# A change to a kernel

A Trainium2 kernel in raw Bass. Each change is traced through the code before it is run; then its result is given, and at the end why.

## The inputs

From the reference program:

~~~python
kernel_name = 'mk_xattn_ffn_d1_seqx_r4_c09d8c'
~~~

The reference program's inputs, by name, type and shape:

~~~text
x: float32 [8, 100, 256]
ctx_1024: float32 [8, 361, 256]
L0_ffn_ln1_g: float32 [256]
L0_ffn_ln1_b: float32 [256]
L0_ffn_attn_w: float32 [256, 256]
L0_ffn_ln2_g: float32 [256]
L0_ffn_ln2_b: float32 [256]
L0_ffn_gate_w: float32 [8, 256]
L0_ffn_gate_proj: float32 [8, 1024, 256]
L0_ffn_up_proj: float32 [8, 1024, 256]
L0_ffn_down_proj: float32 [8, 256, 1024]
~~~

## The kernel

This version passes the check below. Parts that the changes do not touch are left out, as marked.

~~~python
from contextlib import ExitStack
import concourse.bass as bass
from concourse import mybir
# ... lines 4 to 9 stand in the diff
NB = 8
J = 100
NI = 361
H = 256
HC = H // 128
F = 1024
FC = F // 128
NE = 8
BR = 25
KB = 16
CB = 5
NC = 3
CR = CB * BR
LAST = NI - (NC - 1) * CR
W = J + NC * CB - 1
END_K, END_R = (NI - 1) // BR, (NI - 1) % BR
G = 4
# ... lines 27 to 32 stand in the diff
        def sb(name, shape, dt=F32):
            return stack.enter_context(nc.sbuf_tensor(name, shape, dt))
        def sem(name):
            return stack.enter_context(nc.semaphore(name))
# ... lines 37 to 42 stand in the diff
        shared = sb("shared", [128, HC * NB * NC * CR])
        trail = sb("trail", [128, W + 1, 2 * BR + 1], BF16)
        stage = sb("stage", [128, NC, NB, J])
        ctxn = sb("ctxn", [128, NC, NB, H])
        xs = sb("xs", [128, NB, H])
        xn = sb("xn", [128, NB, H])
        xT = sb("xT", [128, HC, NB, J])
        attn_w = sb("attn_w", [128, HC, H])
        gate_w = sb("gate_w", [128, HC, NE])
        ln_w = sb("ln_w", [128, 4, HC])
        ident = sb("ident", [128, 128])
        sel = sb("sel", [NB, NB, CR])
        seed = sb("seed", [128, 2 * BR], BF16)
        first = sb("first", [128, 2])
        bn6 = sb("bn6", [128, NB, 6])
        mv = sb("mv", [128, NB, 2])
        std = sb("std", [128, NB])
        rstd = sb("rstd", [128, NB])
        sq = sb("sq", [128, H])
        aa = sb("aa", [128, NC, NB])
        bb = sb("bb", [128, NB])
        bbT = sb("bbT", [NB, J])
        eps = sb("eps", [128, 1])
        best = sb("best", [128, 2, BR])
        step_in = sb("step_in", [128, 2, 2 * BR], BF16)
        top = sb("top", [128, NB, 8])
        logit = sb("logit", [128, NB, NE])
        topi = sb("topi", [128, NB, 8], U32)
# ... lines 71 to 81 stand in the diff
        assert 2 * NA <= half.shape[1]
# ... lines 83 to 90 stand in the diff
        s_small = sem("small_loaded")
        s_w = [sem(f"expert_loaded{i}") for i in range(RING)]
        s_pool = sem("constants_ready")
        s_v = sem("vector_step")
        s_var = sem("variances_ready")
        s_std = sem("std_ready")
        s_norm = sem("normed_ready")
        s_tr = sem("transposed")
        s_trc = sem("transposed_copied")
        s_bb = sem("column_norms_ready")
        s_aa = sem("row_norms_ready")
        s_bbp = sem("column_norms_turned")
        s_bbT = sem("column_norms_copied")
        s_dot = sem("products_ready")
        s_sqd = sem("squares_ready")
        s_dist = sem("distances_ready")
        s_skew = [sem(f"distances_skewed{c}") for c in range(NC)]
        s_rows = [sem(f"distance_rows_stored{c}") for c in range(NC)]
        s_prow = [sem(f"path_rows_stored{c}") for c in range(NC)]
        s_back = sem("path_steps")
        s_path = sem("path_copied")
        s_unskew = [sem(f"path_staged{c}") for c in range(NC)]
        s_exp = sem("expanded")
        s_x2 = sem("residual_added")
        s_y = sem("second_norm")
        s_z = sem("third_norm")
        s_att = sem("attn_ready")
# ... lines 118 to 123 stand in the diff
        s_silu = sem("silu_ready")
        s_hid = sem("hidden_ready")
# ... lines 126 to 136 stand in the diff
            sp.dma_start(ctxT[:, :, :, 0:NI], ctx_t).then_inc(s_ct, 16)
            for c in range(NC):
                n = CR if c < NC - 1 else LAST
                sp.dma_start(ctxn[0:n, c, :, :], ctx_n[c * CR:c * CR + n, :, :]).then_inc(s_cn, 16)
            sp.dma_start(attn_w[:, :, :], attn_t).then_inc(s_small, 16)
            sp.dma_start(gate_w[:, :, :], gate_t).then_inc(s_small, 16)
            sp.dma_start(ln_w[:, :, :], ln).then_inc(s_small, 16)
            sp.wait_ge(s_pool, 1)
            for c in range(NC):
                sp.wait_ge(s_dist, 2 * (c + 1))
                sp.dma_start(rows_out[c * CR:(c + 1) * CR, :, :], stage[0:CR, c, :, :]).then_inc(s_rows[c], 16)
            for c in range(NC):
                sp.wait_ge(s_rows[c], 16)
                for k in range(c * CB, (c + 1) * CB):
                    sp.dma_start(big[k:128:KB, :, k:k + J],
                                 rows_out[k * BR:(k + 1) * BR, :, :].rearrange("r b j -> b r j")
                                 ).then_inc(s_skew[c], 16)
            def load_expert(e):
                r = weights[:, e % RING, :]
                n = HC * F
                sp.dma_start(r[:, 0:n], gate_proj[e]).then_inc(s_w[e % RING], 16)
                sp.dma_start(r[:, n:2 * n], up_proj[e]).then_inc(s_w[e % RING], 16)
                sp.dma_start(r[:, 2 * n:3 * n], down_proj[e]).then_inc(s_w[e % RING], 16)
            for e in range(RING):
                load_expert(e)
            sp.wait_ge(s_path, NC)
            for k in range(NC * CB):
                sp.dma_start(rows_back[k * BR:(k + 1) * BR, :, :].rearrange("r b j -> b r j"),
                             big[k:128:KB, :, k:k + J]).then_inc(s_prow[k // CB], 16)
# ... lines 166 to 178 stand in the diff
            pool.memset(ident[:, :], 0.0).then_inc(s_pool, 1)
            pool.memset(sel[:, :, :], 1.0).then_inc(s_pool, 1)
            pool.wait_ge(s_pool, 3)
            pool.affine_select(out=ident[:, :], in_=ident[:, :], compare_op=ALU.not_equal, fill=1.0,
                               base=0, pattern=[[-1, 128]], channel_multiplier=1).then_inc(s_pool, 1)
            pool.affine_select(out=sel[:, :, :], in_=sel[:, :, :], compare_op=ALU.is_equal, fill=0.0,
                               base=0, pattern=[[-1, NB], [0, CR]], channel_multiplier=1).then_inc(s_pool, 1)
            pool.memset(ctxT[:, :, :, NI:NC * CR], 0.0).then_inc(s_pool, 1)
            pool.memset(aa[:, :, :], 0.0).then_inc(s_pool, 1)
            pool.memset(eps[:, :], EPS).then_inc(s_pool, 1)
            pool.memset(cost[:, 0, :], BIG).then_inc(s_pool, 1)
# ... lines 190 to 201 stand in the diff
            act.wait_ge(s_pool, POOL_EARLY)
            for c in range(NC):
                n = CR if c < NC - 1 else LAST
                for b in range(NB):
                    if c + b:
                        act.wait_ge(s_aa, c * NB + b)
                    nc.scalar.activation(sq[0:n, :], ctxn[0:n, c, b, :], ACT.Square,
                                         accum_out=aa[0:n, c, b:b + 1]).then_inc(s_aa, 1)
            act.wait_ge(s_var, 1)
            nc.scalar.activation(std[0:J, :], mv[0:J, :, 1], ACT.Sqrt, bias=eps[0:J, :]).then_inc(s_std, 1)
            for b in range(NB):
                act.wait_ge(s_norm, b + 1)
                act.wait_ge(s_aa, NC * NB + b)
                nc.scalar.activation(sq[0:J, :], xn[0:J, b, :], ACT.Square,
                                     accum_out=bb[0:J, b:b + 1]).then_inc(s_aa, 1)
            for c in range(HC):
                for h in range(2):
                    act.wait_ge(s_tr, 2 * c + h + 1)
                    nc.scalar.activation(xT[:, c, G * h:G * h + G, :],
                                         bank[2 * c + h][:, 0:G * J].rearrange("p (b j) -> p b j", b=G),
                                         ACT.Copy, scale=-2.0).then_inc(s_trc, 1)
            for n in range(2 * NC):
                act.wait_ge(s_sqd, G * (n + 1))
                c, h = n // 2, n % 2
                v = stage[0:CR, c, G * h:G * h + G, :]
                nc.scalar.activation(v, v, ACT.Sqrt).then_inc(s_dist, 1)
            for n in range(NC):
                s0, s1 = W * (NC - 1 - n) // NC, W * (NC - n) // NC
                act.wait_ge(s_back, W - s0)
                nc.scalar.activation(big[:, :, s0:s1].rearrange("p r w -> p w r"),
                                     trail[:, s0:s1, 2:2 * BR + 1:2][:, :, ::-1],
                                     ACT.Copy).then_inc(s_path, 1)
            for n in range(3):
                for g in range(2):
                    act.wait_ge(s_var, 2 + 2 * n + g)
                    nc.scalar.activation(std[0:J, G * g:G * g + G], mv[0:J, G * g:G * g + G, 1],
                                         ACT.Sqrt, bias=eps[0:J, :]).then_inc(s_std, 1)
                if n == 1:
                    act.wait_ge(s_small, 48)
                if n >= 1:
                    for b in range(NB):
                        act.wait_ge(s_tr, 4 + (n - 1) * NB + b + 1)
                        if n == 2:
                            act.wait_ge(s_att, NB)
                        for c in range(HC):
                            last = nc.scalar.activation(xT[:, c, b, :], bank[2 + b % 2][:, c * J:(c + 1) * J],
                                                        ACT.Identity, scale=ln_w[:, 2 * n - 2, c:c + 1],
                                                        bias=ln_w[:, 2 * n - 1, c:c + 1])
# ... lines 250 to 273 stand in the diff
            def link(ins):
                done[0] += 1
                ins.then_inc(s_v, 1)
                dve.wait_ge(s_v, done[0])
            def stats(g0, g1):
                for b in range(g0, g1):
                    last = nc.vector.bn_stats(out=bn6[0:J, b, :], in_=xs_of[b])
                link(last)
                for b in range(g0, g1):
                    last = nc.vector.bn_aggr(out=mv[0:J, b, :], in_=bn6[0:J, b, :])
                last.then_inc(s_var, 1)
            dve.wait_ge(s_x, 16)
            xs_of = [xs[0:J, b, :] for b in range(NB)]
            stats(0, NB)
            dve.wait_ge(s_std, 1)
            dve.wait_ge(s_var, 1)
            link(nc.vector.reciprocal(rstd[0:J, :], std[0:J, :]))
            for b in range(NB):
                nc.vector.tensor_scalar(xn[0:J, b, :], xs[0:J, b, :], mv[0:J, b, 0:1], rstd[0:J, b:b + 1],
                                        ALU.subtract, ALU.mult).then_inc(s_norm, 1)
            dve.wait_ge(s_bbp, 1)
            nc.vector.tensor_copy(bbT[:, :], bank[4][0:NB, 0:J]).then_inc(s_bbT, 1)
            dve.wait_ge(s_aa, NC * NB)
            for n in range(2 * NC):
                dve.wait_ge(s_dot, n + 1)
                c, h = n // 2, n % 2
                for b in range(G * h, G * h + G):
                    nc.vector.tensor_scalar(stage[0:CR, c, b, :], bank[D_BANK[n]][0:CR, (b % G) * J:(b % G + 1) * J],
                                            aa[0:CR, c, b:b + 1], 0.0, ALU.add, ALU.max).then_inc(s_sqd, 1)
            dve.wait_ge(s_pool, POOL_EARLY)
            nc.vector.memset(seed[:, :], 0.0)
            nc.vector.tensor_reduce(first[:, 0:1], ident[:, 0:128:KB], AX_X, ALU.add)
            link(nc.vector.tensor_reduce(first[:, 1:2], ident[:, END_K:128:KB], AX_X, ALU.add))
            nc.vector.tensor_scalar(cost[:, 0, 0:1], first[:, 0:1], -BIG, BIG, ALU.mult, ALU.add)
            at = 2 * (BR - 1 - END_R) + 1
            link(nc.vector.tensor_copy(seed[:, at:at + 1], first[:, 1:2]))
            for s in range(W):
                if s % CB == 0 and s // CB < NC:
                    dve.wait_ge(s_skew[s // CB], 16 * CB)
                nc.vector.stream_shuffle(cost[:, s + 1, 0:1], cost[:, s, BR:BR + 1],
                                         [(p & 16) | ((p - 1) & 15) for p in range(32)]).then_inc(s_v, 1)
                nc.vector.tensor_tensor(best[:, s % 2, :], cost[:, s, 0:BR], cost[:, s, 1:BR + 1], ALU.min).then_inc(s_v, 1)
                done[0] += 2
                dve.wait_ge(s_v, done[0])
                link(nc.vector.tensor_tensor_scan(cost[:, s + 1, 1:BR + 1], best[:, s % 2, :], big[:, :, s],
                                                  cost[:, s + 1, 0:1], ALU.min, ALU.add))
            dve.wait_ge(s_pool, POOL_ALL)
            up_c, dg_c, lf_c = cost[:, 1:W + 1, 0:BR], cost[:, 0:W, 0:BR], cost[:, 0:W, 1:BR + 1]
# ... lines 322 to 324 left out
            least = big[:, :, :].rearrange("p r w -> p (r w)").rearrange("p (w r) -> p w r", r=BR)
            link(nc.vector.tensor_tensor(least, up_c, lf_c, ALU.min))
            nc.vector.tensor_tensor(up_o, up_c, lf_c, ALU.is_le)
            link(nc.vector.tensor_tensor(dg_o, dg_c, least, ALU.is_le))
            link(nc.vector.tensor_tensor(up_o, dg_o, up_o, ALU.is_lt))
            link(nc.vector.tensor_tensor(lf_o, dg_o, up_o, ALU.is_equal))
            down = [(p & 16) | min((p & 15) + 1, 15) for p in range(32)]
            for m in (ups, goes):
                link(nc.vector.stream_shuffle(m[:, 0:W - 1, 0, 0], m[:, 1:W, BR, 0], down))
            step0 = step_in[:, 0, :]
            link(nc.vector.tensor_copy(step0, seed[:, :]))
            for s in reversed(range(W)):
                if s < W - 1:
                    nc.vector.stream_shuffle(trail[:, s, 0:1], trail[:, s + 1, 2 * BR:2 * BR + 1], down).then_inc(s_v, 1)
                    t = trail[:, s + 1, 0:2]
                    pair = bass.AP(tensor=t.tensor, offset=t.offset, ap=[list(t.ap[0]), [2, BR], [2, 2]])
                    nc.vector.tensor_tensor(step0.rearrange("p (r t) -> p r t", t=2), pair,
                                            goes[:, s + 1, 0:BR, :], ALU.mult).then_inc(s_v, 1)
                    done[0] += 2
                    dve.wait_ge(s_v, done[0])
                nc.vector.tensor_tensor_scan(trail[:, s, 1:2 * BR + 1],
                                             ups[:, s, 0:BR, :].rearrange("p r t -> p (r t)"), step0,
                                             trail[:, s, 0:1], ALU.mult, ALU.add).then_inc(s_back, 1)
                dve.wait_ge(s_back, W - s)
            for b in range(NB):
                dve.wait_ge(s_exp, b + 1)
                nc.vector.tensor_tensor(xs[0:J, b, :], xs[0:J, b, :], bank[b % 2][0:J, 0:H], ALU.add).then_inc(s_x2, 1)
            srcs = [xs, xn, xn]
            for n in range(3):
                if n == 2:
                    for b in range(NB):
                        dve.wait_ge(s_att, b + 1)
                        dve.wait_ge(s_y, b + 1)
                        nc.vector.tensor_tensor(hs[0:J, b, :], xn[0:J, b, :], bank[4 + b % 2][0:J, 0:H],
                                                ALU.add).then_inc(s_h, 1)
                src = [xs, xn, hs][n]
                dst = [xn, zs, zs][n]
                up = [s_y, s_z, s_t][n]
                got = [s_x2, s_y, s_h][n]
                xs_of = [src[0:J, b, :] for b in range(NB)]
                dve.wait_ge(got, NB)
                if n:
                    dve.wait_ge([None, s_y, s_z][n], NB)
                for g in range(2):
                    stats(G * g, G * g + G)
                    dve.wait_ge(s_std, 2 + 2 * n + g)
                    dve.wait_ge(s_var, 2 + 2 * n + g)
                    link(nc.vector.reciprocal(rstd[0:J, G * g:G * g + G], std[0:J, G * g:G * g + G]))
# ... lines 373 to 383 stand in the diff
                last = nc.vector.max(out=top[0:J, b, :], in_=logit[0:J, b, :])
            link(last)
# ... lines 386 to 416 stand in the diff
            for c in range(HC):
                for h in range(2):
                    for b in range(G * h, G * h + G):
                        pe.wait_ge(s_norm, b + 1)
                        last = nc.tensor.transpose(bank[2 * c + h][:, (b % G) * J:(b % G + 1) * J],
                                                   xn[0:J, b, c * 128:(c + 1) * 128], ident[0:J, 0:J])
                    last.then_inc(s_tr, 1)
            pe.wait_ge(s_aa, NC * NB + NB)
            nc.tensor.transpose(bank[4][0:NB, 0:J], bb[0:J, :], ident[0:J, 0:J]).then_inc(s_bbp, 1)
            pe.wait_ge(s_bbT, 1)
            pe.wait_ge(s_ct, 16)
            pe.wait_ge(s_trc, 4)
            for n in range(2 * NC):
                c, h = n // 2, n % 2
                for b in range(G * h, G * h + G):
                    o = bank[D_BANK[n]][0:CR, (b % G) * J:(b % G + 1) * J]
                    for kc in range(HC):
                        nc.tensor.matmul(o, ctxT[:, kc, b, c * CR:(c + 1) * CR], xT[:, kc, b, :],
                                         start=(kc == 0), stop=False)
                    last = nc.tensor.matmul(o, sel[:, b, :], bbT[:, :], start=False, stop=True)
                last.then_inc(s_dot, 1)
            for c in range(NC):
                pe.wait_ge(s_unskew[c], 16)
            for b in range(NB):
                if b >= 2:
                    pe.wait_ge(s_x2, b - 1)
                for c in range(NC):
                    n = CR if c < NC - 1 else LAST
                    last = nc.tensor.matmul(bank[b % 2][0:J, 0:H], stage[0:n, c, b, :], ctxn[0:n, c, b, :],
                                            start=(c == 0), stop=(c == NC - 1))
                last.then_inc(s_exp, 1)
            def turn(n, src_sem):
                for b in range(NB):
                    pe.wait_ge(src_sem, b + 1)
                    if b >= 2:
                        pe.wait_ge(s_trc, 4 + n * NB + b - 1)
                    for c in range(HC):
                        last = nc.tensor.transpose(bank[2 + b % 2][:, c * J:(c + 1) * J],
                                                   zs[0:J, b, c * 128:(c + 1) * 128], ident[0:J, 0:J])
                    last.then_inc(s_tr, 1)
            turn(0, s_z)
            pe.wait_ge(s_small, 48)
            for b in range(NB):
                pe.wait_ge(s_trc, 4 + b + 1)
                if b >= 2:
                    pe.wait_ge(s_h, b - 1)
                for c in range(HC):
                    last = nc.tensor.matmul(bank[4 + b % 2][0:J, 0:H], xT[:, c, b, :], attn_w[:, c, :],
                                            start=(c == 0), stop=(c == HC - 1))
                last.then_inc(s_att, 1)
            turn(1, s_t)
            for b in range(NB):
                pe.wait_ge(s_trc, 4 + NB + b + 1)
                for c in range(HC):
# ... lines 471 to 519 stand in the diff
    import concourse.bacc as bacc
    from concourse.bass_utils import run_bass_kernel_spmd
    def by_partition(a, axis):
        a = np.moveaxis(np.asarray(a), axis, 0)
        return np.moveaxis(a.reshape((a.shape[0] // 128, 128) + a.shape[1:]), 0, 1)
    ctx = np.asarray(ctx_1024)
    ln = np.stack([np.asarray(v) for v in (L0_ffn_ln1_g, L0_ffn_ln1_b, L0_ffn_ln2_g, L0_ffn_ln2_b)])
    laid = {
        "x": np.asarray(x).transpose(1, 0, 2),
        "ctx_t": by_partition(ctx, 2),
        "ctx_n": ctx.transpose(1, 0, 2),
        "ln": by_partition(ln, 1).transpose(0, 2, 1),
        "attn_t": by_partition(L0_ffn_attn_w, 1),
        "gate_t": by_partition(L0_ffn_gate_w, 1),
        "gate_proj": np.stack([by_partition(w, 1) for w in np.asarray(L0_ffn_gate_proj)]).reshape(NE, 128, HC * F),
        "up_proj": np.stack([by_partition(w, 1) for w in np.asarray(L0_ffn_up_proj)]).reshape(NE, 128, HC * F),
        "down_proj": np.stack([by_partition(w, 1) for w in np.asarray(L0_ffn_down_proj)]).reshape(NE, 128, FC * H),
    }
    nc = bacc.Bacc("TRN2", target_bir_lowering=False, num_devices=1)
    arrays, args = {}, []
# ... lines 540 to 546 stand in the diff
~~~

## The check

Each version is built for the chip and then run in the instruction-level simulator with its race detector on. The run must end, and the outputs must be finite and agree with the reference within bounds. A version can fail by a data race, a semaphore race, a deadlock, NaN or inf, wrong values, a read of memory that it has not written, or a refusal by the build. The simulator fills memory that was never written with NaN and refuses most reads of bytes that still belong to an earlier tile.

## Change 1, to the kernel above

~~~diff
--- before.py
+++ after.py
@@ -4,6 +4,7 @@
 F32 = mybir.dt.float32
 BF16 = mybir.dt.bfloat16
 U32 = mybir.dt.uint32
+I32 = mybir.dt.int32
 ALU = mybir.AluOpType
 ACT = mybir.ActivationFunctionType
 AX_X = mybir.AxisListType.X
@@ -27,6 +28,12 @@
 BIG = 1e30
 EPS = 1e-5
 RING = 3
+TOP = 2
+ST = 128
+NT = (TOP * NB * J + NE * (ST - 1)) // ST
+MT = -(-NB * J // ST)
+ROW = H + 4
+ID, W2, WD, E1 = H, H + 1, H + 2, H + 3
 EW = 3 * HC * F
 def align_and_route(nc, x, ctx_t, ctx_n, ln, attn_t, gate_t, gate_proj, up_proj, down_proj, out):
     with ExitStack() as stack:
@@ -37,6 +44,7 @@
         bank = [stack.enter_context(nc.psum_tensor(f"bank{i}", [128, 512], F32)) for i in range(8)]
         rows_out = nc.dram_tensor("distance_rows", (NC * CR, NB, J), F32, kind="Internal").ap()
         rows_back = nc.dram_tensor("path_rows", (NC * CR, NB, J), F32, kind="Internal").ap()
+        routed = nc.dram_tensor("routed_rows", (NT * ST, ROW), F32, kind="Internal").ap()
         weights = sb("weights", [128, RING, EW])
         big = sb("big", [128, BR, W])
         cost = sb("cost", [128, W + 1, BR + 1])
@@ -71,11 +79,39 @@
         topf = sb("topf", [128, NB, 2])
         tops = sb("tops", [128, NB, 2])
         iota_e = sb("iota_e", [128, NE])
-        comb = sb("comb", [128, NB, NE])
-        comb2 = sb("comb2", [128, NB, NE])
-        act_g = sb("act_g", [128, 2, 512])
-        hid = sb("hid", [128, 2, 512])
-        hidT = sb("hidT", [128, 2, 4, J])
+        picked = sb("picked", [128, TOP, NB, NE])
+        chosen = sb("chosen", [128, NB, NE], BF16)
+        before = sb("before", [128, ST], BF16)
+        ones = sb("ones", [128, 128], BF16)
+        count = sb("count", [128, NE])
+        steps = sb("steps", [128, MT])
+        more = sb("more", [128, NE, MT])
+        tiles = sb("tiles", [128, NE])
+        zero8 = sb("zero8", [128, NE])
+        ends = sb("ends", [128, NE])
+        base = sb("base", [128, NE])
+        place = sb("place", [128, NB, NE])
+        hit = sb("hit", [128, TOP, NB, NE])
+        placef = sb("placef", [128, TOP, NB])
+        slot = sb("slot", [128, TOP, NB], U32)
+        tile_no = sb("tile_no", [128, NT])
+        passed = sb("passed", [128, NT, NE])
+        tile_e = sb("tile_e", [128, NT])
+        wrap = sb("wrap", [128, 2, NT])
+        tile_w = sb("tile_w", [128, NT])
+        table = sb("table", [1, 2, NT], I32)
+        ends_i = sb("ends_i", [1, NE], I32)
+        blank = sb("blank", [128, ROW])
+        slot_w = sb("slot_w", [128, NT])
+        flat = cost[:, :, :].rearrange("p s r -> p (s r)")
+        act_g = flat[:, 0:1024].rearrange("p (q f) -> p q f", q=2)
+        hid = flat[:, 1024:2048].rearrange("p (q f) -> p q f", q=2)
+        row_in = flat[:, 2048:2560].rearrange("p (q h) -> p q h", q=2)
+        flat = big[:, :, :].rearrange("p r w -> p (r w)")
+        hidT = flat[:, 0:1024].rearrange("p (q f s) -> p q f s", q=2, f=4)
+        tT = flat[:, 1024:1536].rearrange("p (q c s) -> p q c s", q=2, c=HC)
+        scaled = flat[:, 1536:2048].rearrange("p (q h) -> p q h", q=2)
+        token = sb("token", [128, 2], U32)
         ctxT = shared[:, :].rearrange("p (c b r) -> p c b r", c=HC, b=NB)
         half = shared[:, :].bitcast(BF16)
         NA = (W + 1) * (BR + 1) * 2
@@ -83,8 +119,10 @@
         ups = half[:, 0:NA].rearrange("p (s r t) -> p s r t", s=W + 1, t=2)
         goes = half[:, NA:2 * NA].rearrange("p (s r t) -> p s r t", s=W + 1, t=2)
         spare = ctxn[:, :, :, :].rearrange("p c b h -> p (c b h)")
-        zs = spare[:, 0:NB * H].rearrange("p (b h) -> p b h", b=NB)
-        hs = spare[:, NB * H:2 * NB * H].rearrange("p (b h) -> p b h", b=NB)
+        zs = spare[:, 0:NB * ROW].rearrange("p (b h) -> p b h", b=NB)
+        hs = spare[:, NB * ROW:NB * (ROW + H)].rearrange("p (b h) -> p b h", b=NB)
+        rows = shared[:, 0:NT * ROW].rearrange("p (t h) -> p t h", t=NT)
+        wflat = weights[:, :, :].rearrange("p r n -> p (r n)")
         s_x = sem("x_loaded")
         s_ct = sem("ctx_t_loaded")
         s_cn = sem("ctx_n_loaded")
@@ -118,6 +156,7 @@
         s_h = sem("h_ready")
         s_t = sem("t_ready")
         s_log = sem("logits_ready")
+        s_sum = sem("x_plus_h_ready")
         s_dif = sem("gate_difference")
         s_sig = sem("gate_weights")
         s_gu = sem("gate_up_ready")
@@ -126,11 +165,25 @@
         s_ht = sem("hidden_turned")
         s_htc = sem("hidden_copied")
         s_down = sem("down_ready")
-        s_acc = sem("expert_added")
-        s_out = sem("stored")
+        s_o = sem("tile_scaled")
+        s_rin = sem("tile_rows_copied")
+        s_in = sem("tile_inputs_ready")
+        s_in_t = sem("tile_inputs_turned")
+        s_ready = sem("experts_ready")
+        s_blank = sem("routed_rows_cleared")
+        s_rank = sem("ranks_ready")
+        s_pick = sem("choices_for_ranks")
+        s_slot = sem("slots_ready")
+        s_table = sem("tables_ready")
+        s_scat = sem("rows_routed")
+        s_load = [sem(f"routed_rows_loaded{i}") for i in range(NT // 4)]
+        s_tiles = sem("tiles_on_chip")
+        s_init = sem("output_started")
+        s_added = sem("tile_added")
         block = stack.enter_context(nc.Block())
+        POOL_EARLY = 11
+        POOL_ALL = POOL_EARLY + 11
         D_BANK = [5, 6, 7, 0, 1, 2]
-        ITEMS = [(e, b) for e in range(NE) for b in range(NB)]
         @block.sync
         def _(sp):
             sp.dma_start(xs[0:J, :, :], x).then_inc(s_x, 16)
@@ -166,13 +219,26 @@
             for c in range(NC):
                 sp.wait_ge(s_prow[c], 16 * CB)
                 sp.dma_start(stage[0:CR, c, :, :], rows_back[c * CR:(c + 1) * CR, :, :]).then_inc(s_unskew[c], 16)
+            for e in range(RING):
+                sp.wait_ge(s_w[e], 48)
+                sp.sem_inc(s_ready, 1)
+            sp.wait_ge(s_sum, 1)
+            sp.dma_start(out[0:NB * J, :].rearrange("(b j) h -> j b h", b=NB), xs[0:J, :, :]).then_inc(s_init, 16)
+            sp.wait_ge(s_scat, 16 * TOP * NB)
+            for i in range(NT // 4):
+                sp.dma_start(rows[:, 4 * i:4 * i + 4, :],
+                             routed[4 * i * ST:4 * (i + 1) * ST, :].rearrange("(t p) h -> p t h", p=ST)
+                             ).then_inc(s_load[i], 16)
+            for i in range(NT // 4):
+                sp.wait_ge(s_load[i], 16)
+                sp.sem_inc(s_tiles, 4)
+            sp.wait_ge(s_table, 1)
             for e in range(RING, NE):
-                sp.wait_ge(s_down, NB * (e - RING + 1))
+                last_tile = sp.value_load(ends_i[0:1, e - RING:e - RING + 1], min_val=0, max_val=NT)
+                sp.wait_ge(s_down, last_tile * 2)
                 load_expert(e)
-            for b in range(NB):
-                sp.wait_ge(s_acc, NB * (NE - 1) + b + 1)
-                sp.dma_start(out[:, b, :], xs[0:J, b, :]).then_inc(s_out, 16)
-            sp.wait_ge(s_out, 16 * NB)
+                sp.wait_ge(s_w[e % RING], 48 * (e // RING + 1))
+                sp.sem_inc(s_ready, 1)
         @block.gpsimd
         def _(pool):
             pool.memset(big[:, :, :], BIG).then_inc(s_pool, 1)
@@ -190,12 +256,45 @@
             pool.memset(trail[:, :, :], 0.0).then_inc(s_pool, 1)
             pool.iota(iota_e[:, :], pattern=[[1, NE]], base=0, channel_multiplier=0,
                       allow_small_or_imprecise_dtypes=True).then_inc(s_pool, 1)
+            pool.iota(steps[:, :], pattern=[[ST, MT]], base=0, channel_multiplier=0,
+                      allow_small_or_imprecise_dtypes=True).then_inc(s_pool, 1)
+            pool.iota(tile_no[:, :], pattern=[[1, NT]], base=0, channel_multiplier=0,
+                      allow_small_or_imprecise_dtypes=True).then_inc(s_pool, 1)
+            pool.memset(zero8[:, :], 0.0).then_inc(s_pool, 1)
+            pool.memset(ones[:, :], 1.0).then_inc(s_pool, 1)
+            pool.memset(before[:, :], 1.0).then_inc(s_pool, 1)
+            pool.memset(blank[:, :], 0.0).then_inc(s_pool, 1)
+            pool.wait_ge(s_pool, POOL_EARLY + 6)
+            pool.affine_select(out=before[:, :], in_=before[:, :], compare_op=ALU.is_gt, fill=0.0,
+                               base=0, pattern=[[1, ST]], channel_multiplier=-1).then_inc(s_pool, 1)
+            pool.iota(blank[:, ID:ID + 1], pattern=[[0, 1]], base=NB * J, channel_multiplier=1,
+                      allow_small_or_imprecise_dtypes=True).then_inc(s_pool, 1)
+            pool.wait_ge(s_pool, POOL_EARLY + 8)
+            for t in range(NT):
+                pool.dma_start(routed[t * ST:(t + 1) * ST, :], blank[:, :]).then_inc(s_blank, 16)
             pool.wait_ge(s_dot, 6)
             pool.memset(ups[:, :, :, 0], 0.0).then_inc(s_pool, 1)
             pool.memset(ups[:, :, :, 1], 1.0).then_inc(s_pool, 1)
             pool.memset(goes[:, :, :, :], 0.0).then_inc(s_pool, 1)
-        POOL_EARLY = 11
-        POOL_ALL = POOL_EARLY + 3
+            pool.wait_ge(s_exp, NB)
+            pool.iota(zs[:, :, ID], pattern=[[J, NB]], base=0, channel_multiplier=1,
+                      allow_small_or_imprecise_dtypes=True).then_inc(s_pool, 1)
+            pool.wait_ge(s_pool, POOL_ALL + 1)
+            pool.wait_ge(s_blank, 16 * NT)
+            pool.wait_ge(s_slot, 1)
+            for b in range(NB):
+                for k in range(TOP):
+                    pool.indirect_dma_start(routed[:, :], bass.IndirectOffsetOnAxis(ap=slot[0:J, k, b:b + 1], axis=0),
+                                            zs[0:J, b, :], None).then_inc(s_scat, 16)
+            pool.wait_ge(s_init, 16)
+            for t in range(NT):
+                p = t % 2
+                pool.wait_ge(s_o, t + 1)
+                if t:
+                    pool.wait_ge(s_added, 16 * t)
+                pool.indirect_dma_start(out[:, :], bass.IndirectOffsetOnAxis(ap=token[:, p:p + 1], axis=0),
+                                        scaled[:, p, :], None, compute_op=ALU.add).then_inc(s_added, 16)
+            pool.wait_ge(s_added, 16 * NT)
         @block.scalar
         def _(act):
             act.wait_ge(s_cn, 16 * NC)
@@ -250,24 +349,38 @@
                         last.then_inc(s_trc, 1)
             act.wait_ge(s_dif, 1)
             nc.scalar.activation(tops[0:J, :, :], tops[0:J, :, :], ACT.Sigmoid).then_inc(s_sig, 1)
-            for n in range(2 * len(ITEMS)):
-                q = n % 2
+            def silu(n, q):
                 act.wait_ge(s_gu, n + 1)
-                if n >= 2:
+                if not isinstance(n, int) or n >= 2:
                     act.wait_ge(s_hid, n - 1)
-                nc.scalar.activation(act_g[0:J, q, :], bank[q][0:J, :], ACT.Silu).then_inc(s_silu, 1)
-                if n >= 1:
-                    m = n - 1
-                    act.wait_ge(s_ht, m + 1)
-                    if m >= 2:
-                        act.wait_ge(s_down, (m - 2) // 2 + 1)
-                    nc.scalar.activation(hidT[:, m % 2, :, :], bank[4 + m % 2][:, 0:4 * J].rearrange("p (f j) -> p f j", f=4),
-                                         ACT.Copy).then_inc(s_htc, 1)
-            m = 2 * len(ITEMS) - 1
-            act.wait_ge(s_ht, m + 1)
-            act.wait_ge(s_down, (m - 2) // 2 + 1)
-            nc.scalar.activation(hidT[:, m % 2, :, :], bank[4 + m % 2][:, 0:4 * J].rearrange("p (f j) -> p f j", f=4),
-                                 ACT.Copy).then_inc(s_htc, 1)
+                nc.scalar.activation(act_g[:, q, :], bank[q][:, :], ACT.Silu).then_inc(s_silu, 1)
+            def copy_hidden(n, q):
+                act.wait_ge(s_ht, n + 1)
+                if not isinstance(n, int) or n >= 2:
+                    act.wait_ge(s_down, n - 1)
+                nc.scalar.activation(hidT[:, q, :, :], bank[4 + q][:, :].rearrange("p (f j) -> p f j", f=4),
+                                     ACT.Copy).then_inc(s_htc, 1)
+            def row_copy(t, p):
+                act.wait_ge(s_tiles, t + 1)
+                if not isinstance(t, int) or t >= 2:
+                    act.wait_ge(s_in_t, t - 1)
+                nc.scalar.activation(row_in[:, p, :], rows[:, bass.ds(t, 1), 0:H].rearrange("p a h -> p (a h)"),
+                                     ACT.Copy).then_inc(s_rin, 1)
+            def tile(t, p):
+                row_copy(t + 1, 1 - p)
+                silu(2 * t + 1, 1)
+                copy_hidden(2 * t, 0)
+                silu(2 * t + 2, 0)
+                copy_hidden(2 * t + 1, 1)
+            row_copy(0, 0)
+            silu(0, 0)
+            tile(0, 0)
+            with act.Fori(0, (NT - 2) // 2) as i:
+                tile(2 * i + 1, 1)
+                tile(2 * i + 2, 0)
+            silu(2 * NT - 1, 1)
+            copy_hidden(2 * NT - 2, 0)
+            copy_hidden(2 * NT - 1, 1)
         @block.vector
         def _(dve):
             done = [0]
@@ -373,11 +486,11 @@
                     for b in range(G * g, G * g + G):
                         if n == 2:
                             dve.wait_ge(s_tr, 4 + b + 1)
-                        nc.vector.tensor_scalar(dst[0:J, b, :], src[0:J, b, :], mv[0:J, b, 0:1], rstd[0:J, b:b + 1],
+                        nc.vector.tensor_scalar(dst[0:J, b, 0:H], src[0:J, b, :], mv[0:J, b, 0:1], rstd[0:J, b:b + 1],
                                                 ALU.subtract, ALU.mult).then_inc(up, 1)
             for b in range(NB):
                 last = nc.vector.tensor_tensor(xs[0:J, b, :], xs[0:J, b, :], hs[0:J, b, :], ALU.add)
-            link(last)
+            last.then_inc(s_sum, 1)
             dve.wait_ge(s_log, NB)
             link(nc.vector.tensor_copy(logit[0:J, :, :], bank[6][0:J, 0:NB * NE].rearrange("p (b e) -> p b e", b=NB)))
             for b in range(NB):
@@ -386,31 +499,87 @@
             for b in range(NB):
                 nc.vector.max_index(out=topi[0:J, b, :], in_max=top[0:J, b, :], in_values=logit[0:J, b, :])
             nc.vector.tensor_tensor(tops[0:J, :, 0], top[0:J, :, 0], top[0:J, :, 1], ALU.subtract)
-            link(nc.vector.tensor_tensor(tops[0:J, :, 1], top[0:J, :, 1], top[0:J, :, 0], ALU.subtract))
+            nc.vector.tensor_tensor(tops[0:J, :, 1], top[0:J, :, 1], top[0:J, :, 0], ALU.subtract).then_inc(s_dif, 1)
+            dve.wait_ge(s_dif, 1)
             link(nc.vector.tensor_copy(topf[0:J, :, :], topi[0:J, :, 0:2]))
-            dve.sem_inc(s_dif, 1)
+            for k in range(TOP):
+                last = nc.vector.tensor_tensor(picked[0:J, k, :, :], iota_e[0:J, :].unsqueeze(1).to_broadcast([J, NB, NE]),
+                                               topf[0:J, :, k:k + 1].to_broadcast([J, NB, NE]), ALU.is_equal)
+            link(last)
+            nc.vector.tensor_tensor(chosen[0:J, :, :], picked[0:J, 0, :, :], picked[0:J, 1, :, :],
+                                    ALU.add).then_inc(s_pick, 1)
+            nc.vector.tensor_copy(zs[0:J, :, E1], topf[0:J, :, 0])
             dve.wait_ge(s_sig, 1)
-            for b in range(NB):
-                nc.vector.tensor_scalar(comb[0:J, b, :], iota_e[0:J, :], topf[0:J, b, 0:1], tops[0:J, b, 0:1],
-                                        ALU.is_equal, ALU.mult)
-                last = nc.vector.tensor_scalar(comb2[0:J, b, :], iota_e[0:J, :], topf[0:J, b, 1:2], tops[0:J, b, 1:2],
-                                               ALU.is_equal, ALU.mult)
+            nc.vector.tensor_copy(zs[0:J, :, W2], tops[0:J, :, 1])
+            nc.vector.tensor_tensor(zs[0:J, :, WD], tops[0:J, :, 0], tops[0:J, :, 1], ALU.subtract)
+            dve.wait_ge(s_rank, 1)
+            link(nc.vector.tensor_copy(count[:, :], bank[7][:, NB * NE:NB * NE + NE]))
+            link(nc.vector.tensor_tensor(more[:, :, :], count[:, :].unsqueeze(2).to_broadcast([128, NE, MT]),
+                                         steps[:, :].unsqueeze(1).to_broadcast([128, NE, MT]), ALU.is_gt))
+            link(nc.vector.tensor_reduce(tiles[:, :], more[:, :, :], AX_X, ALU.add))
+            link(nc.vector.tensor_tensor_scan(ends[:, :], tiles[:, :], zero8[:, :], 0.0, ALU.add, ALU.add))
+            link(nc.vector.tensor_tensor(base[:, :], ends[:, :], tiles[:, :], ALU.subtract))
+            link(nc.vector.tensor_scalar(base[:, :], base[:, :], float(ST), None, ALU.mult))
+            link(nc.vector.tensor_tensor(place[0:J, :, :], bank[7][0:J, 0:NB * NE].rearrange("p (b e) -> p b e", b=NB),
+                                         base[0:J, :].unsqueeze(1).to_broadcast([J, NB, NE]), ALU.add))
+            for k in range(TOP):
+                last = nc.vector.tensor_tensor(hit[0:J, k, :, :], picked[0:J, k, :, :], place[0:J, :, :], ALU.mult)
             link(last)
-            link(nc.vector.tensor_tensor(comb[0:J, :, :], comb[0:J, :, :], comb2[0:J, :, :], ALU.add))
-            for n in range(2 * len(ITEMS)):
-                q = n % 2
+            link(nc.vector.tensor_reduce(placef[0:J, :, :], hit[0:J, :, :, :], AX_X, ALU.add))
+            nc.vector.tensor_copy(slot[0:J, :, :], placef[0:J, :, :]).then_inc(s_slot, 1)
+            link(nc.vector.tensor_tensor(passed[:, :, :], ends[:, :].unsqueeze(1).to_broadcast([128, NT, NE]),
+                                         tile_no[:, :].unsqueeze(2).to_broadcast([128, NT, NE]), ALU.is_le))
+            link(nc.vector.tensor_reduce(tile_e[:, :], passed[:, :, :], AX_X, ALU.add))
+            link(nc.vector.tensor_scalar(tile_e[:, :], tile_e[:, :], float(NE - 1), None, ALU.min))
+            nc.vector.tensor_scalar(wrap[:, 0, :], tile_e[:, :], float(RING), -float(RING), ALU.is_ge, ALU.mult)
+            link(nc.vector.tensor_scalar(wrap[:, 1, :], tile_e[:, :], float(2 * RING), -float(RING), ALU.is_ge, ALU.mult))
+            link(nc.vector.tensor_tensor(wrap[:, 0, :], wrap[:, 0, :], wrap[:, 1, :], ALU.add))
+            link(nc.vector.tensor_tensor(tile_w[:, :], wrap[:, 0, :], tile_e[:, :], ALU.add))
+            nc.vector.tensor_scalar(table[:, 1, :], tile_w[0:1, :], float(EW), None, ALU.mult)
+            nc.vector.tensor_copy(table[:, 0, :], tile_e[0:1, :])
+            nc.vector.tensor_copy(ends_i[:, :], ends[0:1, :]).then_inc(s_table, 1)
+            def inputs(t, p):
+                dve.wait_ge(s_in_t, t + 1)
+                if not isinstance(t, int) or t >= 2:
+                    dve.wait_ge(s_gu, 2 * t - 2)
+                for c in range(HC):
+                    last = nc.vector.tensor_scalar(tT[:, p, c, :], bank[7][:, c * ST:(c + 1) * ST],
+                                                   ln_w[:, 2, c:c + 1], ln_w[:, 3, c:c + 1], ALU.mult, ALU.add)
+                last.then_inc(s_in, 1)
+            def hidden(n, q):
                 dve.wait_ge(s_silu, n + 1)
-                if n >= 2:
+                if not isinstance(n, int) or n >= 2:
                     dve.wait_ge(s_ht, n - 1)
-                nc.vector.tensor_tensor(hid[0:J, q, :], act_g[0:J, q, :], bank[2 + q][0:J, :], ALU.mult).then_inc(s_hid, 1)
-                if q == 1 and n >= 3 or n == 2 * len(ITEMS) - 1:
-                    for m in ([n // 2 - 1] if n < 2 * len(ITEMS) - 1 else [n // 2 - 1, n // 2]):
-                        e, b = ITEMS[m]
-                        dve.wait_ge(s_down, m + 1)
-                        if e:
-                            dve.wait_ge(s_acc, NB * (e - 1) + b + 1)
-                        nc.vector.scalar_tensor_tensor(xs[0:J, b, :], bank[6 + m % 2][0:J, 0:H], comb[0:J, b, e:e + 1],
-                                                       xs[0:J, b, :], ALU.mult, ALU.add).then_inc(s_acc, 1)
+                nc.vector.tensor_tensor(hid[:, q, :], act_g[:, q, :], bank[2 + q][:, :], ALU.mult).then_inc(s_hid, 1)
+            def scale(t, p):
+                dve.wait_ge(s_down, 2 * t + 2)
+                if not isinstance(t, int) or t >= 2:
+                    dve.wait_ge(s_added, 16 * (t - 1))
+                nc.vector.tensor_copy(token[:, p:p + 1], rows[:, bass.ds(t, 1), ID])
+                nc.vector.tensor_scalar(scaled[:, p, :], bank[6][:, 0:H], slot_w[:, bass.ds(t, 1)], None,
+                                        ALU.mult).then_inc(s_o, 1)
+            inputs(0, 0)
+            hidden(0, 0)
+            hidden(1, 1)
+            inputs(1, 1)
+            hidden(2, 0)
+            dve.wait_ge(s_tiles, NT)
+            link(nc.vector.tensor_tensor(slot_w[:, :], rows[:, :, E1], tile_e[:, :], ALU.is_equal))
+            link(nc.vector.tensor_tensor(slot_w[:, :], rows[:, :, WD], slot_w[:, :], ALU.mult))
+            link(nc.vector.tensor_tensor(slot_w[:, :], rows[:, :, W2], slot_w[:, :], ALU.add))
+            def tile(t, p):
+                hidden(2 * t + 1, 1)
+                inputs(t + 1, 1 - p)
+                scale(t - 1, 1 - p)
+                hidden(2 * t + 2, 0)
+            tile(1, 1)
+            tile(2, 0)
+            with dve.Fori(1, (NT - 2) // 2) as i:
+                tile(2 * i + 1, 1)
+                tile(2 * i + 2, 0)
+            hidden(2 * NT - 1, 1)
+            scale(NT - 2, 0)
+            scale(NT - 1, 1)
         @block.tensor
         def _(pe):
             pe.wait_ge(s_pool, POOL_EARLY)
@@ -471,49 +640,80 @@
                     last = nc.tensor.matmul(bank[6][0:J, b * NE:(b + 1) * NE], xT[:, c, b, :], gate_w[:, c, :],
                                             start=(c == 0), stop=(c == HC - 1))
                 last.then_inc(s_log, 1)
-            def gate_up(n):
-                q = n % 2
-                e, b = ITEMS[n // 2]
-                if b == 0 and q == 0:
-                    pe.wait_ge(s_w[e % RING], 48 * (e // RING + 1))
-                if n >= 2:
+            pe.wait_ge(s_pick, 1)
+            chosen_f = chosen[0:J, :, :].rearrange("p b e -> p (b e)")
+            nc.tensor.matmul(bank[7][0:J, 0:NB * NE], before[0:J, 0:J], chosen_f, start=True, stop=False)
+            for d in range(1, NB):
+                nc.tensor.matmul(bank[7][0:J, d * NE:NB * NE], ones[0:J, 0:J], chosen_f[:, 0:(NB - d) * NE],
+                                 start=False, stop=(d == NB - 1))
+            for b in range(NB):
+                last = nc.tensor.matmul(bank[7][:, NB * NE:NB * NE + NE], ones[0:J, :], chosen_f[:, b * NE:(b + 1) * NE],
+                                        start=(b == 0), stop=(b == NB - 1))
+            last.then_inc(s_rank, 1)
+            pe.wait_ge(s_table, 1)
+            def expert(t):
+                return pe.value_load(table[0:1, 0, bass.ds(t, 1)], min_val=0, max_val=NE - 1)
+            def place_of(t):
+                return pe.value_load(table[0:1, 1, bass.ds(t, 1)], min_val=0, max_val=(RING - 1) * EW)
+            def turn_in(t, p):
+                pe.wait_ge(s_rin, t + 1)
+                if not isinstance(t, int) or t >= 1:
+                    pe.wait_ge(s_in, t)
+                for c in range(HC):
+                    last = nc.tensor.transpose(bank[7][:, c * ST:(c + 1) * ST],
+                                               row_in[:, p, c * 128:(c + 1) * 128],
+                                               ident[:, :])
+                last.then_inc(s_in_t, 1)
+            def gate_up(n, q, p, at):
+                if not isinstance(n, int) or n >= 2:
                     pe.wait_ge(s_hid, n - 1)
                 for k in range(2):
                     for c in range(HC):
-                        o = k * HC * F + c * F + q * 512
-                        last = nc.tensor.matmul(bank[2 * k + q][0:J, :], xT[:, c, b, :],
-                                                weights[:, e % RING, o:o + 512],
+                        nc_o = (k * HC + c) * F + q * 512
+                        last = nc.tensor.matmul(bank[2 * k + q][:, :], tT[:, p, c, :], wflat[:, bass.ds(at + nc_o, 512)],
                                                 start=(c == 0), stop=(c == HC - 1))
                 last.then_inc(s_gu, 1)
-            def turn_down(n):
-                q = n % 2
-                m = n // 2
-                e, b = ITEMS[m]
+            def first_half(t, p):
+                e, at = expert(t), place_of(t)
+                pe.wait_ge(s_ready, e + 1)
+                pe.wait_ge(s_in, t + 1)
+                gate_up(2 * t, 0, p, at)
+            def turn_hidden(n, q):
                 pe.wait_ge(s_hid, n + 1)
-                if n >= 2:
+                if not isinstance(n, int) or n >= 2:
                     pe.wait_ge(s_htc, n - 1)
                 for f in range(4):
-                    last = nc.tensor.transpose(bank[4 + q][:, f * J:(f + 1) * J], hid[0:J, q, f * 128:(f + 1) * 128],
-                                               ident[0:J, 0:J])
+                    last = nc.tensor.transpose(bank[4 + q][:, f * ST:(f + 1) * ST], hid[:, q, f * 128:(f + 1) * 128],
+                                               ident[:, :])
                 last.then_inc(s_ht, 1)
+            def down(n, q, t, p, at):
                 pe.wait_ge(s_htc, n + 1)
-                if q == 0:
-                    if m >= 2:
-                        pe.wait_ge(s_acc, m - 1)
-                    if m == 0:
-                        pe.wait_ge(s_dif, 1)
+                if q == 0 and (not isinstance(t, int) or t >= 1):
+                    pe.wait_ge(s_o, t)
                 for f in range(4):
                     o = 2 * HC * F + (4 * q + f) * H
-                    last = nc.tensor.matmul(bank[6 + m % 2][0:J, 0:H], hidT[:, q, f, :],
-                                            weights[:, e % RING, o:o + H],
-                                            start=(q == 0 and f == 0), stop=(q == 1 and f == 3))
-                if q == 1:
-                    last.then_inc(s_down, 1)
-            gate_up(0)
-            for n in range(1, 2 * len(ITEMS)):
-                gate_up(n)
-                turn_down(n - 1)
-            turn_down(2 * len(ITEMS) - 1)
+                    last = nc.tensor.matmul(bank[6][:, 0:H], hidT[:, q, f, :],
+                                            wflat[:, bass.ds(at + o, H)], start=(q == 0 and f == 0), stop=(q == 1 and f == 3))
+                last.then_inc(s_down, 1)
+            def tile(t, p):
+                here = place_of(t)
+                gate_up(2 * t + 1, 1, p, here)
+                turn_hidden(2 * t, 0)
+                if not isinstance(t, int) or t:
+                    down(2 * t - 1, 1, t - 1, 1 - p, place_of(t - 1))
+                if not isinstance(t, int) or t < NT - 1:
+                    turn_in(t + 1, 1 - p)
+                    first_half(t + 1, 1 - p)
+                turn_hidden(2 * t + 1, 1)
+                down(2 * t, 0, t, p, here)
+            turn_in(0, 0)
+            first_half(0, 0)
+            tile(0, 0)
+            with pe.Fori(0, (NT - 2) // 2) as i:
+                tile(2 * i + 1, 1)
+                tile(2 * i + 2, 0)
+            tile(NT - 1, 1)
+            down(2 * NT - 1, 1, NT - 1, 1, place_of(NT - 1))
 def kernel(x, ctx_1024, L0_ffn_ln1_g, L0_ffn_ln1_b, L0_ffn_attn_w, L0_ffn_ln2_g, L0_ffn_ln2_b,
            L0_ffn_gate_w, L0_ffn_gate_proj, L0_ffn_up_proj, L0_ffn_down_proj):
     import numpy as np
@@ -540,7 +740,7 @@
     for name, a in laid.items():
         arrays[name] = np.ascontiguousarray(a)
         args.append(nc.dram_tensor(name, a.shape, mybir.dt.from_np(a.dtype), kind="ExternalInput").ap())
-    args.append(nc.dram_tensor("out", (J, NB, H), F32, kind="ExternalOutput").ap())
+    args.append(nc.dram_tensor("out", (NB * J + ST, H), F32, kind="ExternalOutput").ap())
     align_and_route(nc, *args)
     got = run_bass_kernel_spmd(nc, [arrays], core_ids=[0]).results[0]["out"]
-    return np.ascontiguousarray(got.transpose(1, 0, 2))
+    return np.ascontiguousarray(got[0:NB * J].reshape(NB, J, H))
~~~

### Trace

1. Hunks in order.
- `I32` added.
- Constants: TOP=2, ST=128, NT=(1600+1016)//128=20, MT=7, ROW=260, ID..E1=256..259.
- DRAM `routed`, 2560×260.
- `comb`, `comb2` and the `act_g`/`hid`/`hidT` tensors go; routing tensors come; `act_g`, `hid`, `row_in` alias `cost`; `hidT`, `tT`, `scaled` alias `big`.
- `zs` rows widen to 260, `hs` moves; `rows` aliases `shared`; `wflat`.
- `s_sum` added.
- New semaphores; `POOL_ALL`=22.
- SP: `s_ready`, initial store to `out`, five loads of `routed`, register wait on `s_down`.
- Pool: constants, blanking, scatters, accumulating scatters.
- ACT: `silu`, `copy_hidden`, `row_copy`, `Fori`.
- DVE: `dst[...,0:H]`, `s_sum`.
- DVE: routing tables, `inputs`, `hidden`, `scale`.
- PE: rank matmuls in bank 7, tile pipeline, down in bank 6.
- Host: `out` becomes 928×256.

2. Do the aliases fit? W=114. `cost` holds 115×26=2990 ≥ 2560; `big` 25×114=2850 ≥ 2048; `rows` 20×260=5200 ≤ 2×8×375=6000; `hs` ends at 8×516=4128 ≤ 6144. All fit. The removed tensors freed 4096+4096+3200+512 bytes per partition; the new ones take about 4.5 KB, so the total shrinks.

3. Pool count. After the first 11 come eight increments (`steps`, `tile_no`, `zero8`, `ones`, `before`, `blank`, the select, the id iota), giving 19, then three `ups`/`goes` memsets, giving 22 = `POOL_ALL`; the `zs` iota is 23 = `POOL_ALL + 1`. `wait_ge(s_pool, POOL_EARLY + 6)` = 17 precedes the select and the id iota; 19 precedes the blanking DMAs. Counts agree. The `zs` iota overwrites `ctxn` only after `s_exp` reaches 8.

4. Are all scattered columns written? `zs[0:J,b,0:H]` by the last norm, ID by Pool, E1, W2, WD by DVE before `then_inc(s_slot, 1)`; Pool waits 23, `s_blank` 320 and `s_slot`. E1, W2 and WD are different elements, and several `link` waits follow them. Every byte of `zs[0:J,b,:]` has a writer.

5. Rank groups in bank 7. The first group (columns 0:64) stops before the second `start=True` on columns 64:72. The Trainium skill, "PSUM — Partial Sum Buffer", says such a start clears written-bits and leaves data, so the ranks survive. Counts up to 800 are exact in fp32. Slots are unique, and Σ⌈count/128⌉ ≤ 20. `turn_in(0)` overwrites bank 7 only after `pe.wait_ge(s_table, 1)`, which follows the reads of `count` and `place`.

6. Table writes. `table[:,1,:]`, `table[:,0,:]`, `ends_i` are consecutive DVE writes and only the last increments `s_table`; the DVE queue is strict FIFO per the same page. `wrap` gives e mod 3 for 0..7: e=7 gives 7−3−3=1. Unused tiles clamp to expert 7, and `s_ready` reaches 8.

7. Deadlock around expert loads? Expert 3 loads at `s_down` ≥ 2·ends[0]. PE reaches `first_half(t+1)` after `down(2t-1)`, so `s_down`=2t there. Tile t+1 needing expert e≥3 requires 2·ends[e−3] ≤ 2t. If experts e−2, e−1 together held no tile, ends[e−3]=t+1 and PE would stall; that needs two empty experts among 1600 picks, unlikely. With one tile between, ends[e−3]=t, satisfied exactly.

8. Pipeline order. PE: `turn_in(0)`, gu0, gu1, ht0, `turn_in(1)`, gu2 (needs `s_in`≥2, `s_hid`≥1), ht1, down0. DVE: inputs0, hidden0, hidden1, inputs1, hidden2. ACT: silu1, copy0 (needs ht0), silu2 (needs gu2), copy1. Each wait is met earlier in the other streams. Middle trip t=10: DVE hidden21, inputs11 (needs `s_in_t`≥12), scale9 (`s_down`≥20), hidden22; PE issues down19, `turn_in(11)`, gu22, then down20 waiting `s_o`≥10. Consistent. Last: ACT row copies 0..19, silus 0..39; DVE tiles 1..18, then hidden39, scale18, scale19; PE down38 waits `s_o`≥19, and scale18 needs `s_down`≥38, given by down37 earlier in `tile(19)`. No cycle.

9. Banks and buffers. Bank 7: `inputs(t)` reads after `s_in_t`≥t+1, `turn_in(t)` writes after `s_in`≥t. Bank 6: `scale` after 2t+2, next start after `s_o`. `tT[p]` rewrite waits `s_gu`≥2t−2, covering gu 2t−3, the last reader. `hidT[q]` waits `s_down`≥n−1, `row_in[p]` waits `s_in_t`≥t−1. `scaled[p]` and `token[p]` wait `s_added`≥16(t−1); Pool keeps one accumulating DMA in flight, so the count is unambiguous. Indices within a tile are unique: blank rows carry 800+p. These close.

10. `token` visibility. `tensor_copy(token...)` has no increment; the next DVE instruction increments `s_o`, and Pool reads after it. Same FIFO argument as step 6.

11. The removed link after the residual sum. Before, `link(last)` followed `xs = xs + hs`; now `last.then_inc(s_sum, 1)` has no DVE wait. The next instruction writes `logit` from bank 6, and DVE never reads `xs` again; SP waits `s_sum`. No hazard.

12. `topf` copy. `max_index` writes `topi`; `dve.wait_ge(s_dif, 1)` follows the later subtract, then `topf` reads `topi`. ACT's sigmoid rewrites `tops` after the same increment; DVE reads after `s_sig`. Ordered.

13. Who writes `out[800:928]` before it is read? The initial store covers `out[0:NB * J, :]` only. The accumulating scatter with `compute_op=ALU.add` sends every blank slot to row 800+p; 960 of the 2560 slots are blank, so this happens on every input. The Trainium skill, "DMA: Bandwidth & Descriptors", says an accumulating DMA reads its destination before writing it. Those 128 rows have no writer in the printed code. The blank contribution is finite times `slot_w`=0, but the destination is unwritten, so the sum is whatever the simulator placed there, NaN if output tensors are filled like other memory. The host cuts these rows off with `got[0:NB * J]`. Whether the runner zeroes outputs is not printed.

14. Build. New forms: waits on register values (`last_tile * 2`, `e + 1`, loop expressions), register offsets on matmul moving operands, and `tile` on PE holding several `value_load` results per loop body. The PE `value_load` reads SBUF `table` after `s_table`. No 2-byte PSUM write occurs; GpSimd touches no PSUM. `dve.wait_ge(s_rank, 1)` reads bank 7 with one PSUM input per instruction. On register budgets, the Trainium skill does not say.

15. Semaphore ambiguity. `s_w[e % RING]` is waited at whole multiples of 48, each load issued after the previous full count; `s_scat` and `s_blank` are waited at full totals; each `s_load[i]` has one DMA. `s_ready` and `s_tiles` come from SP after completed waits.

16. Weighing. Ordering steps close, deadlock needs improbable routing, and the real rows receive x+h plus two weighted expert outputs. The one open point is step 13: the accumulate reads unwritten padding rows of `out` on every schedule. Those rows never reach the compared output, but the check counts a read of unwritten memory as a failure, and it is the only certain irregularity; it is first met at the first tile holding a blank slot. The forecast is a read of unwritten memory, with a pass as the close alternative.

Verdict before the run: it reads memory that it has not written, or goes out of bounds (chance of passing: 45 in 100).

### Result

The version passed the check.

## Why change 1 passed

A near version failed with a data race:

~~~text
PsumBankConflict: PSUM bank conflict (core 0): PE WRITE(bank6) and the earlier DVE READ(bank6) both use PSUM bank 6, partitions 0-31, and nothing orders them: the earlier instruction is DVE instruction #909 and engine PE is only synchronized with DVE instructions through #907.
[cut]
~~~

From that version to this one (the hunks that bear on the fault; 2 others are left out):

~~~diff
--- before.py
+++ after.py
@@ -548,5 +544,5 @@
                     dve.wait_ge(s_gu, 2 * t - 2)
                 for c in range(HC):
-                    last = nc.vector.tensor_scalar(tT[:, p, c, :], bank[7][:, (2 * p + c) * ST:(2 * p + c + 1) * ST],
+                    last = nc.vector.tensor_scalar(tT[:, p, c, :], bank[7][:, c * ST:(c + 1) * ST],
                                                    ln_w[:, 2, c:c + 1], ln_w[:, 3, c:c + 1], ALU.mult, ALU.add)
                 last.then_inc(s_in, 1)
@@ -561,5 +557,5 @@
                     dve.wait_ge(s_added, 16 * (t - 1))
                 nc.vector.tensor_copy(token[:, p:p + 1], rows[:, bass.ds(t, 1), ID])
-                nc.vector.tensor_scalar(scaled[:, p, :], bank[6][:, p * H:(p + 1) * H], slot_w[:, bass.ds(t, 1)], None,
+                nc.vector.tensor_scalar(scaled[:, p, :], bank[6][:, 0:H], slot_w[:, bass.ds(t, 1)], None,
                                         ALU.mult).then_inc(s_o, 1)
             inputs(0, 0)
@@ -662,8 +658,8 @@
             def turn_in(t, p):
                 pe.wait_ge(s_rin, t + 1)
-                if not isinstance(t, int) or t >= 2:
-                    pe.wait_ge(s_in, t - 1)
+                if not isinstance(t, int) or t >= 1:
+                    pe.wait_ge(s_in, t)
                 for c in range(HC):
-                    last = nc.tensor.transpose(bank[7][:, (2 * p + c) * ST:(2 * p + c + 1) * ST],
+                    last = nc.tensor.transpose(bank[7][:, c * ST:(c + 1) * ST],
                                                row_in[:, p, c * 128:(c + 1) * 128],
                                                ident[:, :])
@@ -692,9 +689,9 @@
             def down(n, q, t, p, at):
                 pe.wait_ge(s_htc, n + 1)
-                if q == 0 and (not isinstance(t, int) or t >= 2):
-                    pe.wait_ge(s_o, t - 1)
+                if q == 0 and (not isinstance(t, int) or t >= 1):
+                    pe.wait_ge(s_o, t)
                 for f in range(4):
                     o = 2 * HC * F + (4 * q + f) * H
-                    last = nc.tensor.matmul(bank[6][:, p * H:(p + 1) * H], hidT[:, q, f, :],
+                    last = nc.tensor.matmul(bank[6][:, 0:H], hidT[:, q, f, :],
                                             wflat[:, bass.ds(at + o, H)], start=(q == 0 and f == 0), stop=(q == 1 and f == 3))
                 last.then_inc(s_down, 1)
~~~

The tightest place is PSUM bank 6, shared by PE's `down` matmuls and DVE's `scale`. The near version alternated halves, `bank[6][:, p * H:(p + 1) * H]`, and `down` waited only `pe.wait_ge(s_o, t - 1)` from t ≥ 2. That covers scale(t−2), the last reader of the same half, but not scale(t−1), which reads the other half of the same bank. The message reports this kind of pair: a PE write and an earlier DVE read of bank 6, partitions 0-31, with PE synchronized through #907 while the read is #909. The numbers fit the first `down` of tile t against scale(t−1): PE's latest wait on DVE is `s_in` from the last instruction of `inputs(t + 1)`, the `token` copy comes next, and the bank-6 read is two instructions after that increment, as #909 is after #907.

The rule comes from the Trainium skill, "PSUM — Partial Sum Buffer": two engines on one bank and quadrant collide even at different columns, so guarding goes by bank. The message agrees.

This version uses `bank[6][:, 0:H]` with `pe.wait_ge(s_o, t)` from t ≥ 1. `s_o` rises on the bank-6 read itself, so t increments mean scale(t−1) is complete, and `dve.wait_ge(s_down, 2 * t + 2)` orders the other direction. Bank 7 got the same tightening, `pe.wait_ge(s_in, t)`; the printed message reports no conflict there. The pass settles nothing about the chip.

The trace in hindsight. Step 16 went wrong; step 13 described the access correctly and left its effect open. Step 13 says the sum is "NaN if output tensors are filled like other memory", and step 16 says "the check counts a read of unwritten memory as a failure". Step 16 assumed that accumulating into `out` rows 800..927 would count as such a read, and the pass shows that it did not. The check does list such a read as a failure, but the mechanism it prints fills unwritten memory with NaN and refuses most reads of bytes that still belong to an earlier tile. Only the accumulating scatters read those rows, and `got[0:NB * J]` drops them. The access stands in this passing version; what the rows held is not shown, and step 13 itself admitted the runner was not printed.

Step 9 had closed the real risk.

Step 2 is slightly low: the new tensors take 4820 bytes per partition, not about 4.5 KB, against 11904 freed, so its conclusion stands. Step 7 holds: a stall needs two adjacent empty experts, and one tile between meets the wait exactly.

To carry over. When two halves of one PSUM bank serve as a double buffer between PE and DVE, check that each PE write waits for the latest read of the bank, not only of its half. Before forecasting a failure from unwritten padding rows of a float32 DRAM output, such as `out` here, that an accumulating DMA touches, check whether those rows reach any reader or the compared output.
